# A change to a kernel

A Trainium2 kernel in raw Bass. Each change is traced through the code before it is run; then its result is given, and at the end why.

## The inputs

The reference program's inputs, by name, type and shape:

~~~text
L0_attn_hidden_states: float32 [4, 256, 512]
L0_attn_Wqkv: float32 [512, 544]
L0_attn_Wo: float32 [512, 512]
L0_ffn_router_w: float32 [512, 16]
L0_ffn_router_b: float32 [16]
L0_ffn_router_bias: float32 [16]
L0_ffn_ew1: float32 [16, 512, 128]
L0_ffn_eb1: float32 [16, 128]
L0_ffn_ew2: float32 [16, 512, 128]
L0_ffn_eb2: float32 [16, 128]
L0_ffn_ew3: float32 [16, 128, 512]
L0_ffn_eb3: float32 [16, 512]
L0_ffn_sw1: float32 [512, 256]
L0_ffn_sb1: float32 [256]
L0_ffn_sw2: float32 [512, 256]
L0_ffn_sb2: float32 [256]
L0_ffn_sw3: float32 [256, 512]
L0_ffn_sb3: float32 [512]
~~~

## The kernel

This version passes the check below. Parts that the changes do not touch are left out, as marked.

~~~python
from contextlib import ExitStack
import numpy as np
import concourse.bass as bass
from concourse import mybir
# ... lines 5 to 10 stand in the diff
AX_X = mybir.AxisListType.X
ds = bass.ds
P = 128
BATCH, SEQ, DIM = 4, 256, 512
TOKENS = BATCH * SEQ
NT = TOKENS // P
KC = DIM // P
E, GROUPS, INTER = 16, 4, 128
SHARED = 256
CHOICES = 2
JOBS = CHOICES * TOKENS // P + E - 1
JOBS_LEAST = CHOICES * TOKENS // P
ROWS_Y = CHOICES * TOKENS
EG = 4
FIRST = 6
# ... lines 26 to 32 stand in the diff
EARLY = 2
JP = 32
# ... lines 35 to 40 stand in the diff
STEP = 16
STEPS = P // STEP - 1
SPREAD = len(QPART)
# ... lines 44 to 46 left out
GPART = (0, 0, 0, 1, 1, 2)
EPART = (0, 1, 2, 0, 1, 0)
GROWS = len(GPART) * (E + 1)
C_ID, C_IOTA, C_PIDX, C_ROW, C_PART, C_JOIN, C_END = 0, 128, 256, 257, 273, 275, 307
B_UP, B_ONE, B_ID, B_MASK, B_SEL, B_END = 0, 128, 256, 384, 512, 1024
def bf16_parts(a):
    parts, rest = [], a.astype(np.float64)
    for _ in range(3):
        bits = rest.astype(np.float32).view(np.uint32)
        bits = (bits + 0x7FFF + ((bits >> 16) & 1)) & np.uint32(0xFFFF0000)
        part = bits.astype(np.uint32).view(np.float32)
        parts.append(part)
        rest = rest - part
    return np.stack(parts)
def shape_constants():
    i = np.arange(P)
    const_f = np.zeros((P, C_END), np.float32)
# ... lines 64 to 70 stand in the diff
        const_f[0:GROWS, C_PART + n] = part > n
    const_b = np.zeros((P, B_END), np.float32)
    const_b[:, B_UP:B_UP + P] = i[:, None] < i[None, :]
    const_b[:, B_ONE:B_ONE + P] = 1.0
    const_b[:, B_ID:B_ID + P] = np.eye(P)
    const_b[:, B_MASK:B_MASK + P] = np.where(i[None, :] <= i[:, None], 0.0, NEG)
    for c in range(4):
        const_b[:, B_SEL + c * P:B_SEL + (c + 1) * P] = i[:, None] == (i // 32 * 32 + 2 * c + i % 2)[None, :]
    slopes = (2.0 ** (-2.0 ** (-(np.log2(HEADS) - 3)))) ** np.arange(1, HEADS + 1, dtype=np.float64)
    slopes = slopes.astype(np.float32).astype(np.float64)
    pos = np.arange(SEQ, dtype=np.float64)
    rows_q = np.concatenate([
        np.broadcast_to(bf16_parts(slopes)[:, :, None], (3, HEADS, SEQ)),
        bf16_parts(-slopes[:, None] * pos[None, :])])
    at = np.arange(SEQ)
    steps = [(t, n) for t in range(QT) for n in range(1, STEPS + 1)]
    step_q = np.stack([np.where((at // P == t) & (at % P // STEP < n), NEG, 0.0) for t, n in steps])
    step_k = np.stack([(at // P == t) & (at % P // STEP == n) for t, n in steps])
    rows_q = np.concatenate([rows_q, np.broadcast_to(step_q[:, None, :], (len(steps), HEADS, SEQ))]).astype(np.float32)
    rows_k = np.concatenate([np.tile(pos, (3, 1)), np.ones((3, SEQ)), step_k, np.ones((3, SEQ))])
    rows_k = np.repeat(rows_k[:, None, :], BATCH, 1).astype(np.float32)
    return {"const_f": const_f, "const_b": const_b, "rows_q": np.ascontiguousarray(rows_q), "rows_k": rows_k}
def build(nc, x_in, wqkv_in, wo_in, rw_in, rb_in, rbias_in, ew1, eb1, ew2, eb2, ew3, eb3,
          sw1, sb1, sw2, sb2, sw3, sb3, const_f, const_b, rows_q, rows_k, out):
    with ExitStack() as ctx:
# ... lines 96 to 98 left out
        def sem(name):
            if name not in sems:
                sems[name] = ctx.enter_context(nc.semaphore(name))
            return sems[name]
        xn_dram = nc.dram_tensor("xn_dram", (TOKENS, DIM), F32).ap()
        y_dram = nc.dram_tensor("y_dram", (ROWS_Y, DIM), F32).ap()
# ... lines 105 to 114 left out
        sw3s = turns2[:, 0:SHARED // P * DIM].rearrange("p (c d) -> p c d", d=DIM)
        wo = turns2[:].rearrange("p (c d) -> p c d", d=DIM)
        xg_first = turns2[:, SHARED // P * DIM:].rearrange("p (c d) -> p c d", d=DIM)
        rw = sb("rw", [P, KC, 2 * E])
        cf = sb("cf", [P, C_END])
# ... lines 120 to 123 left out
        shb = sb("shb", [P, 2, SHARED // P])
        e3x = sb("e3x", [GROWS, DIM], BF16)
# ... lines 126 to 129 left out
        hv = sb("hv", [P, NT, CHOICES])
# ... lines 131 to 133 left out
        ident = cf[:, C_ID:C_ID + P]
        iota = cf[:, C_IOTA:C_IOTA + P]
# ... lines 136 to 138 left out
        mask = cb[:, None, B_MASK:B_MASK + P].to_broadcast([P, 2, P])
        WORDS = 16640
        arena = sb("arena", [P, WORDS])
# ... lines 142 to 148 stand in the diff
                assert used[kind] <= WORDS, (kind, used[kind])
            v = arena[0:shape[0], at:at + words]
            if dt != F32:
                v = v.bitcast(dt)
            if len(shape) == 2:
                return v
            names = "abcd"[:len(shape) - 1]
            return v.rearrange(f"p ({' '.join(names)}) -> p {' '.join(names)}",
                               **{c: s for c, s in zip(names, shape[1:])})
        xn = view("ffn", [P, NT, DIM])
        yg = view("ffn", [P, NT, CHOICES, DIM], at=0)
        xnT = view("ffn", [P, NT, KC, P])
        sg = view("ffn", [P, 2, SHARED])
        hh = view("ffn", [P, 2, SHARED])
        hT = view("ffn", [P, 2, SHARED])
        gateT = view("ffn", [GROWS, NT, P], BF16)
# ... lines 165 to 167 left out
        rowu = view("ffn", [P, JP], U32)
        rowl = view("ffn", [P, LAST], U32)
        listu = view("ffn", [P, JP], U32)
# ... lines 171 to 183 stand in the diff
        gtop = view("ffn", [P, NT, 8])
        gidx = view("ffn", [P, NT, 8], U32)
        etop = view("ffn", [P, NT, 8])
# ... lines 187 to 189 left out
        keep2 = view("ffn", [P, NT, GROUPS])
        oh = view("ffn", [P, CHOICES, NT, E])
        taken = view("ffn", [P, NT, E], BF16)
# ... lines 193 to 205 stand in the diff
        jex = view("ffn", [1, JP], I32)
        jm = view("ffn", [1, 1], I32)
        later = view("ffn", [1, E // EG - 1])
        need = view("ffn", [1, E // EG - 1], I32)
# ... lines 210 to 218 left out
        sums = (view("att", [P, SEQ], at=kp_at), view("att", [P, SEQ], at=used["att"]))
# ... lines 220 to 228 left out
        xaT = (xaT0, view("att", [P, KC, SEQ], at=pr_at))
        rb = view("att", [P, 2, SEQ], at=pr_at + KC * SEQ)
        qp = view("att", [P, 3, KC, SEQ], BF16, at=pr_at + 2 * 3 * 2 * P)
        def pr_blocks(par, pair):
            return pr[:, par, pair, :].rearrange("p (n h q) -> p n h q", n=3, h=2)
        ps = ctx.enter_context(nc.psum_tensor("ps", [P, 8, 512], F32))
        PS_GU, PS_HT, PS_Y, PS_XT, PS_MISC = 0, 2, 3, 5, 7
# ... lines 236 to 245 stand in the diff
        e3t = xgT[0:GROWS, 1].rearrange("p c q -> p (c q)")
        block = ctx.enter_context(nc.Block())
        LN = tuple(range(QT * b, QT * (b + 1)) for b in range(BATCH))
        ITEMS = (0, 1, 2, None, 3)
        K_RUNS = ((0, 3), (3, 2), (5, 1))
        FIRST_COUNTS = ((1, 2),) * 8 + ((2, 2),) * 2
        def first_heads(b, n):
            i = len(ITEMS) * (b - 2) + n
            at = sum(c for counts in FIRST_COUNTS[:i] for c in counts)
            half = at + FIRST_COUNTS[i][0]
            return range(at, half), range(half, half + FIRST_COUNTS[i][1])
# ... lines 257 to 277 left out
        def ffn_sp(f):
# ... lines 279 to 281 left out
            if f == 1:
                nc.sync.wait_ge(sem("a_wo"), NT)
                nc.sync.dma_start(sw3s, sw3.rearrange("(c p) d -> p c d", p=P)).then_inc(sem("wo_in"), 16)
# ... lines 285 to 298 left out
            def y_rows(tiles):
                for t in tiles:
                    nc.sync.dma_start(yg[:, t], y_dram.rearrange("(c n) d -> n c d", c=CHOICES)[t * P:(t + 1) * P]).then_inc(sem(f"yg{t}"), 16)
# ... lines 302 to 308 left out
            if f == 0:
                nc.sync.wait_ge(sem("s_z"), NT)
                for g in range(2):
                    nc.sync.dma_start(wo[g::2], wo_in.rearrange("(c g p) n -> g p c n", g=2, p=P // 2)[g]).then_inc(sem("wo_in"), 16)
        def att_sp():
            sp = nc.sync
            def outs(b, items=range(len(ITEMS))):
                for n in items:
                    c = ITEMS[n]
                    sp.wait_ge(sem("parts"), len(ITEMS) * b + n + 1)
                    if c is None:
                        for at, count in K_RUNS:
                            sp.dma_start(k_dram[b, :, at:at + count], kp[:, 0:count]).then_inc(sem("k_out"), 16)
# ... lines 322 to 425 left out
        def bias_parts():
# ... lines 427 to 429 left out
            done = [0]
            def link(ins):
                done[0] += 1
                ins.then_inc(sem("e3"), 1)
                pool.wait_ge(sem("e3"), done[0])
            for n in range(2):
                link(pool.tensor_copy(e3x[:], e3f))
                link(pool.tensor_scalar(e3t, e3x[:], cf[0:GROWS, C_PART + n:C_PART + n + 1], None, ALU.mult))
                link(pool.tensor_tensor(e3f, e3f, e3t, ALU.subtract))
# ... lines 439 to 458 stand in the diff
            nc.gpsimd.tensor_tensor(rstd[:, at], varE[:, at], neghalf[:, at], ALU.pow).then_inc(sem("rstd"), 1)
        def ffn_pool(f):
            pool = nc.gpsimd
            if f == 0:
                for n in range(BATCH):
                    ln_rstd(0, n)
# ... lines 465 to 470 stand in the diff
            pool.wait_ge(sem("list"), f + 1)
            def gather(j):
# ... lines 473 to 477 left out
            def scatter(rows, buf, done):
                pool.indirect_dma_start(y_dram, bass.IndirectOffsetOnAxis(ap=rows, axis=0), ysb[:, buf, :], None,
                                        bounds_check=ROWS_Y - 1, oob_is_err=False).then_inc(sem(done), 16)
            def scatter_known(j):
                pool.wait_ge(sem(f"y_sb{f}"), j + 1)
                scatter(rowu[:, j:j + 1], j % 2, f"y_out{f}_{j % 2}")
# ... lines 484 to 488 left out
            for i in range(JOBS_LEAST // 2 + 1, JOBS // 2 + 1):
                with pool.If_lt(pool.to_reg(i - 1 - AHEAD), pool.to_reg(rest)):
# ... lines 491 to 494 left out
            for k, done in enumerate(last):
                pool.wait_ge(sem("rowl"), f + 1)
                pool.wait_ge(sem(f"y_sb{f}"), done)
# ... lines 498 to 505 left out
        def att_pool():
            pool = nc.gpsimd
            def parts(b, n):
                c, i = ITEMS[n], len(ITEMS) * b + n
                r, low = (rb[:, i % 2], qp[:, :, c, :]) if c is not None else (rb[0:HD, i % 2], kp)
                pool.wait_ge(sem("rest"), i + 1)
                pool.tensor_copy(low[:, 1, :], r).then_inc(sem("part"), 1)
                pool.wait_ge(sem("part"), i + 1)
                pool.tensor_tensor(low[:, 2, :], r, low[:, 1, :], ALU.subtract).then_inc(sem("parts"), 1)
            done = [0]
            def link(ins):
                done[0] += 1
                ins.then_inc(sem("pool_chain"), 1)
                pool.wait_ge(sem("pool_chain"), done[0])
            def maxima_parts(b, half):
# ... lines 521 to 527 left out
                pool.tensor_tensor(mp[:, 2, :], mr[:], mp[:, 1, :], ALU.subtract).then_inc(sem("m_parts"), 1)
# ... lines 529 to 560 left out
            def inverse_low():
                pool.tensor_tensor(inverse[:, 2], rest_of, inverse[:, 1], ALU.subtract).then_inc(sem("inverse"), 1)
# ... lines 563 to 588 left out
        def xn_bank(f, t):
            return (PS_XT, PS_XT + 1, PS_Y, PS_Y + 1)[t % 4] if f == 0 else PS_S + t % 2
        def xnT_copy(f, t):
            nc.scalar.wait_ge(sem("xt"), NT * f + t + 1)
            nc.scalar.copy(xnT[:, t].rearrange("p c q -> p (c q)"), ps[:, xn_bank(f, t), :]).then_inc(sem("xnT"), 1)
        def ffn_act(f):
            act = nc.scalar
            def shared_silu(t):
# ... lines 597 to 599 left out
                act.activation(sg[:, t % 2, :], ps[:, PS_GU + t % 2, 0:SHARED], ACT.Silu, bias=shb[:, 0, t % 2:t % 2 + 1]).then_inc(sem("s_silu"), 1)
# ... lines 601 to 612 left out
            act.copy(lgT[:], ps[:, PS_XT, 0:2 * P]).then_inc(sem("lgT"), 1)
            act.wait_ge(sem("lg"), f + 1)
# ... lines 615 to 626 stand in the diff
            act.wait_ge(sem("jex"), f + 1)
            rest = act.value_load(jm[:], min_val=JOBS_LEAST // 2 - AHEAD, max_val=JOBS // 2 - AHEAD)
            first = [expert(j) for j in range(3)]
# ... lines 630 to 637 stand in the diff
            def gather_copy(j, par):
                act.wait_ge(sem(f"xgt{f}"), j + 1)
                act.copy(xgT[:, par].rearrange("p c q -> p (c q)"), ps[:, PS_XT + par, :]).then_inc(sem(f"xgT{f}"), 1)
            def silu(j, par):
                act.wait_ge(sem(f"gu{f}"), j + 1)
                act.activation(sg[:, par, 0:INTER], ps[:, PS_GU + par, 0:P], ACT.Silu, bias=ebj[:, 0, ds(j, 1)]).then_inc(sem(f"silu{f}"), 1)
            def weights_copy(j, par, e):
# ... lines 645 to 652 stand in the diff
            gather_copy(1, 1)
            act.wait_ge(sem("ebj"), f + 1)
# ... lines 655 to 674 left out
            shared(FIRST, NT)
        def att_act():
            act = nc.scalar
            def xa_copy(b, tiles):
# ... lines 679 to 685 left out
            def item(b, n):
# ... lines 687 to 692 left out
                else:
                    if c == 2:
# ... lines 695 to 697 left out
                        act.copy(kvp[:], ps[:, PS_A, 0:SEQ]).then_inc(sem("kvp"), 1)
# ... lines 699 to 701 left out
                    act.copy(qp[:, 0, c, :], ps[:, PS_ST + c, 0:SEQ]).then_inc(sem("q1"), 1)
            def outputs(n):
# ... lines 704 to 706 left out
                if n % 2 == 0:
                    if b >= 2 and c == 0:
                        act.wait_ge(sem("a_wo"), QT * (b - 1))
                    act.copy(aT[b % 2][:, c, :], ps[:, PS_O, 0:SEQ]).then_inc(sem("oT"), 1)
                else:
                    if p >= 1:
                        act.wait_ge(sem(f"odd_in{(p - 1) % 2}"), 32 * ((p - 1) // 2 + 1))
                    act.copy(odd[:], ps[:, PS_O, 0:SEQ]).then_inc(sem("oT"), 1)
# ... lines 715 to 720 left out
            def inverse_high(b):
# ... lines 722 to 724 left out
                act.copy(inverse[:, 0], sums[b % 2]).then_inc(sem("inv_high"), 1)
# ... lines 726 to 768 left out
        def _(act):
            act.dma_start(cf[:], const_f).then_inc(sem("cf_in"), 16)
# ... lines 771 to 773 left out
            act.dma_start(sw12[:, :, 0:SHARED], sw1.rearrange("(c p) f -> p c f", p=P)).then_inc(sem("sw_in"), 16)
            act.dma_start(sw12[:, :, SHARED:], sw2.rearrange("(c p) f -> p c f", p=P)).then_inc(sem("sw_in"), 16)
            act.dma_start(sw3s[:], sw3.rearrange("(c p) d -> p c d", p=P)).then_inc(sem("sw3_in"), 16)
# ... lines 777 to 786 left out
        def ln_stats(f, n):
# ... lines 788 to 796 left out
            at = slice(LN[n][0], LN[n][-1] + 1)
            dve.tensor_scalar(varE[:, at], mv[:, at, 1], EPS, None, ALU.add).then_inc(sem("var"), 1)
        def ln_shift(n):
            dve = nc.vector
            at = slice(LN[n][0], LN[n][-1] + 1)
            dve.wait_ge(sem("rstd"), n + 1)
            dve.scalar_tensor_tensor(out=varE[:, at], in0=mv[:, at, 0], scalar=-1.0, in1=rstd[:, at],
                                     op0=ALU.mult, op1=ALU.mult).then_inc(sem("shift"), 1)
        def ln_rows(f, t):
            dve = nc.vector
            dve.wait_ge(sem("rstd"), BATCH * f + t // QT + 1)
            dve.tensor_scalar(xn[:, t, :], x[:, t, :], mv[:, t, 0:1], rstd[:, t:t + 1],
                              ALU.subtract, ALU.mult).then_inc(sem("xn"), 1)
        def ffn_dve(f):
# ... lines 811 to 813 left out
            def link(ins):
                count[0] += 1
                ins.then_inc(chain, 1)
                dve.wait_ge(chain, count[0])
            def shared_h(t):
                dve.wait_ge(sem("s_silu"), NT * f + t + 1)
# ... lines 820 to 826 stand in the diff
            if f == 0:
                ln_sums(0)
# ... lines 829 to 844 left out
            else:
# ... lines 846 to 848 left out
                shared_h(0)
                shared_h(1)
            def logits():
# ... lines 852 to 858 left out
                dve.tensor_tensor(lg[:], lg[:], bc(red[:, :, None], [P, NT, E]), ALU.subtract).then_inc(sem("lg"), 1)
# ... lines 860 to 865 left out
            def groups(between):
# ... lines 867 to 874 left out
                between()
                link(dve.tensor_copy(idxf[:], gidx[:, :, 0:2]))
                iota4 = bc(iota[:, None, 0:GROUPS], [P, NT, GROUPS])
                dve.tensor_tensor(keep[:], iota4, bc(idxf[:, :, 0:1], [P, NT, GROUPS]), ALU.is_equal)
                link(dve.tensor_tensor(keep2[:], iota4, bc(idxf[:, :, 1:2], [P, NT, GROUPS]), ALU.is_equal))
                link(dve.tensor_tensor(keep[:], keep[:], keep2[:], ALU.add))
                link(dve.tensor_scalar(keep[:], keep[:], -NEG, NEG, ALU.mult, ALU.add))
                link(dve.tensor_tensor(t16[:].rearrange("p t (g j) -> p t g j", g=GROUPS),
                                       sc[:].rearrange("p t (g j) -> p t g j", g=GROUPS),
                                       bc(keep[:, :, :, None], [P, NT, GROUPS, E // GROUPS]), ALU.add))
            def experts():
                for t in range(NT):
                    ins = dve.max(etop[:, t, :], t16[:, t, :])
                link(ins)
                for t in range(NT):
                    ins = dve.max_index(eidx[:, t, :], etop[:, t, :], t16[:, t, :])
                link(ins)
                link(dve.tensor_copy(idxf[:], eidx[:, :, 0:2]))
                dve.tensor_scalar(hv[:], etop[:, :, 0:CHOICES], 0.5, None, ALU.mult)
                iota16 = bc(iota[:, None, 0:E], [P, NT, E])
# ... lines 895 to 951 stand in the diff
            def shared_x(t):
                dve.wait_ge(sem("s_z"), NT * f + t + 1)
                dve.scalar_tensor_tensor(out=x[:, t, :], in0=ps[:, z_bank(t), :], scalar=0.5, in1=x[:, t, :],
# ... lines 955 to 973 stand in the diff
            if f == 0:
                shared_h(1)
            experts()
# ... lines 977 to 1000 stand in the diff
                                         op0=ALU.add, op1=ALU.mult).then_inc(sem(f"h{f}"), 1)
            def rows_out(j, par, first=False):
# ... lines 1003 to 1005 left out
                dve.tensor_copy(ysb[:, par, :], ps[:, PS_Y + par, :]).then_inc(sem(f"y_sb{f}"), 1)
            def last_rows_out(j, par):
                dve.wait_ge(sem(f"y{f}"), j + 1)
                dve.tensor_copy(ysb[:, 2, :], ps[:, PS_Y + par, :]).then_inc(sem(f"y_sb{f}"), 1)
# ... lines 1010 to 1012 left out
            rest = dve.value_load(jm[:], min_val=JOBS_LEAST // 2 - AHEAD, max_val=JOBS // 2 - AHEAD)
            dve.tensor_copy(rowl[:], rowu[:, ds(2 * rest, LAST)]).then_inc(sem("rowl"), 1)
# ... lines 1015 to 1024 left out
                rows_out(2 * i + 3, 1)
                gated(2 * i + 5, 1)
                rows_out(2 * i + 4, 0)
# ... lines 1028 to 1034 stand in the diff
                    pairs_x(t)
                shared_h(7)
                for t in range(2, 5):
                    pairs_x(t)
                shared_x(6)
                pairs_x(5)
                shared_x(7)
                pairs_x(6)
                pairs_x(7)
            return pairs_x, shared_h, shared_x
# ... lines 1045 to 1049 left out
        def att_stats(b):
# ... lines 1051 to 1056 left out
            dve.tensor_scalar(varE[:, 2 * b:2 * b + 2], mv[:, 2 * b:2 * b + 2, 1], EPS, None, ALU.add).then_inc(sem("a_var"), 1)
        def att_norm(b):
# ... lines 1059 to 1062 left out
            for q in range(QT):
                t = QT * b + q
                dve.tensor_scalar(xa[b % 2][:, q, :], x[:, t, :], mv[:, t, 0:1], rstd[:, t:t + 1],
                                  ALU.subtract, ALU.mult).then_inc(sem("a_xn"), 1)
        def att_dve(pairs_x, shared_h, shared_x):
            dve = nc.vector
            link = link_a
            def rest(b, n):
# ... lines 1071 to 1073 left out
                if c is None:
                    dve.wait_ge(sem("k1"), b + 1)
                    dve.scalar_tensor_tensor(out=rb[0:HD, i % 2], in0=ps[0:HD, PS_A, 0:SEQ], scalar=HD ** -0.5, in1=kp[:, 0, :],
                                             op0=ALU.mult, op1=ALU.subtract).then_inc(sem("rest"), 1)
                else:
                    dve.wait_ge(sem("q1"), KC * b + c + 1)
                    dve.tensor_tensor(rb[:, i % 2], ps[:, PS_ST + c, 0:SEQ], qp[:, 0, c, :], ALU.subtract).then_inc(sem("rest"), 1)
# ... lines 1081 to 1083 left out
            def maxima(b, h, bank):
# ... lines 1085 to 1087 left out
                dve.tensor_reduce(m3[:, h // (HEADS // 2), :, h % (HEADS // 2)], ps[:, bank, 0:3 * P].rearrange("p (n k) -> p n k", n=3),
                                  AX_X, ALU.max).then_inc(sem("s_max"), 1)
# ... lines 1090 to 1098 left out
            def invert_half(b, half):
# ... lines 1100 to 1103 left out
                at = sums[b % 2][:, half * P:(half + 1) * P]
                dve.reciprocal(at, at).then_inc(sem("a_inv"), 1)
            def split(b):
# ... lines 1107 to 1109 left out
                dve.tensor_tensor(inverse[:, 2], rest_of, inverse[:, 1], ALU.subtract).then_inc(sem("inverse"), 1)
            def normalise(b, half):
                dve.wait_ge(sem("inverted"), 2 * b + half + 1)
                two = aT[b % 2][:, 2 * half:2 * half + 2].rearrange("p c t -> p (c t)")
                dve.tensor_tensor(two, ps[:, inverse_bank(b, half), :], two, ALU.mult).then_inc(sem("normed"), 1)
            def normalise_last(c):
# ... lines 1116 to 1121 left out
                dve.tensor_tensor(aT[b % 2][:, c, :], aT[b % 2][:, c, :], s, ALU.mult).then_inc(sem("normed_last"), 1)
            def residual(b, t):
                dve.wait_ge(sem("a_wo"), QT * b + t + 1)
                at = QT * b + t
                dve.tensor_tensor(x[:, at, :], ps[:, at_bank(b, t), :], x[:, at, :], ALU.add).then_inc(sem("att_x"), 1)
# ... lines 1127 to 1250 left out
        def shared_up(f, t, parts=(0, 1)):
            pe = nc.tensor
            pair, half = t // 2, t % 2
            if t >= 2:
                pe.wait_ge(sem("s_h"), NT * f + t - 1)
            for part in parts:
                cols = slice(part * SHARED + half * P, part * SHARED + half * P + P)
                o = ps[:, PS_GU + half, part * SHARED:(part + 1) * SHARED].rearrange("p (t q) -> p t q", t=2)
                for c in range(KC):
                    ins = pe.matmul(o, sw12[:, c, cols], xnT[:, 2 * pair:2 * pair + 2, c, :], start=(c == 0), stop=(c == KC - 1))
            if 1 in parts:
                ins.then_inc(sem("s_gu"), 1)
        def ffn_pe(f):
# ... lines 1264 to 1267 left out
            else:
                for t in LN[-1]:
                    xn_turn(f, t)
                shared_up(1, 1, (1,))
# ... lines 1272 to 1275 left out
            for c in range(KC):
                for j in range(NT // 2):
                    for t in range(2):
                        ins = pe.matmul(ps[32 * j:32 * j + 32, PS_XT, t * P:(t + 1) * P], rw[:, c, :], xnT[:, 2 * j + t, c, :],
                                        start=(c == 0 and t == 0), stop=(c == KC - 1), skip_group_check=True)
            ins.then_inc(sem("lt"), 1)
            def logits():
                pe.wait_ge(sem("lgT"), f + 1)
                for t in range(2):
                    ins = pe.transpose(ps[:, PS_MISC, t * P:(t + 1) * P], lgT[:, t * P:(t + 1) * P], ident)
                ins.then_inc(sem("logit"), 1)
# ... lines 1287 to 1304 stand in the diff
                for t in range(NT - 1):
                    n = NT - 1 - t
                    pe.matmul(ps_rank[:, t + 1:, :], ones, bc(taken[:, t:t + 1, :], [P, n, E]), start=False, stop=True,
                              skip_group_check=True)
                for t in range(NT):
                    ins = pe.matmul(ps_count, ones, taken[:, t, :], start=(t == 0), stop=(t == NT - 1))
# ... lines 1311 to 1364 stand in the diff
                pe.wait_ge(sem(f"xg{f}_{j if first else par}"), n)
                rows = xg_first if first else xg
                for c in range(KC):
                    ins = pe.transpose(ps[:, PS_XT + par, c * P:(c + 1) * P], rows[:, par, c * P:(c + 1) * P], ident)
# ... lines 1369 to 1371 left out
            def up(j, par, before=None):
                pe.wait_ge(sem(f"xgT{f}"), j + 1)
                pe.wait_ge(sem(f"wj{f}"), j + 1)
                if before is not None:
                    pe.wait_ge(sem(f"h{f}"), before)
# ... lines 1377 to 1380 left out
                ins.then_inc(sem(f"gu{f}"), 1)
            def down(j, par, e, before=None):
                pe.wait_ge(sem(f"h{f}"), j + 1)
# ... lines 1384 to 1397 stand in the diff
            down(1, 1, expert(1))
            turn(4, 0, 32)
            up(3, 1, 2)
# ... lines 1401 to 1408 left out
                up(2 * i + 5, 1, 2 * i + 4)
                down(2 * i + 4, 0, e4, 2 * i + 3)
# ... lines 1411 to 1422 stand in the diff
            pe = nc.tensor
            pe.wait_ge(sem("s_x"), NT - 2)
            join = cf[:, C_JOIN:C_JOIN + 2 * HD]
# ... lines 1426 to 1432 left out
            def q_product(b, c, chunks=range(KC)):
                if 0 in chunks:
                    pe.wait_ge(sem("a_xaT"), QT * (b + 1))
                    if b == 0 and c == 2:
                        pe.wait_ge(sem("s_x"), NT)
                    if b >= 1:
                        pe.wait_ge(sem("rest"), len(ITEMS) * (b - 1) + ITEMS.index(c) + 1)
                for k in chunks:
                    ins = pe.matmul(ps[:, PS_ST + c, 0:SEQ], wq[:, k, c * P:(c + 1) * P], xaT[b % 2][:, k, :], start=(k == 0), stop=(k == KC - 1))
                if KC - 1 in chunks:
                    ins.then_inc(sem("a_q"), 1)
            def kv_product(b):
                if b >= 1:
                    pe.wait_ge(sem("v_in"), b)
                    pe.wait_ge(sem("rest"), len(ITEMS) * (b - 1) + ITEMS.index(None) + 1)
                pe.wait_ge(sem("a_xaT"), QT * (b + 1))
                for k in range(KC):
                    ins = pe.matmul(ps[32 * k:32 * k + 32, PS_A, 0:SEQ], wkv[:, k, :], xaT[b % 2][:, k, :], start=True, stop=True,
                                    skip_group_check=True)
# ... lines 1452 to 1461 left out
            def scores(b, h, bank):
# ... lines 1463 to 1472 left out
                pe.matmul(o[:, P:3 * P], qside[0:R_MAX, p, h, P:2 * P], kT[0:R_MAX, b, :], start=False, stop=True,
                          skip_group_check=True).then_inc(sem("s_done"), 1)
# ... lines 1475 to 1560 left out
            pe.wait_ge(sem("rest"), len(ITEMS) * BATCH)
            for b in range(BATCH):
                more = b + 1 < BATCH
                for q in range(HEADS // 4):
# ... lines 1565 to 1567 left out
                    if (b, q) == (1, 1):
                        pe.wait_ge(sem("wo_in"), 32)
# ... lines 1570 to 1662 left out
~~~

## The check

Each version is built for the chip and then run in the instruction-level simulator with its race detector on. The run must end, and the outputs must be finite and agree with the reference within bounds. A version can fail by a data race, a semaphore race, a deadlock, NaN or inf, wrong values, a read of memory that it has not written, or a refusal by the build. The simulator fills memory that was never written with NaN and refuses most reads of bytes that still belong to an earlier tile.

## Change 1, to the kernel above

~~~diff
--- before.py
+++ after.py
@@ -5,6 +5,7 @@
 from concourse.alu_op_type import AluOpType as ALU
 F32 = mybir.dt.float32
 BF16 = mybir.dt.bfloat16
+F16 = mybir.dt.float16
 I32 = mybir.dt.int32
 U32 = mybir.dt.uint32
 ACT = mybir.ActivationFunctionType
@@ -26,7 +27,7 @@
 AHEAD = 2
 LEAD = 5
 LAST = LEAD
-BIASED = 3
+OPEN = 3
 DVE_TURNED = 7
 ACT_ROWS = (2, 3)
 LN_AT = (None, None, 4, 3)
@@ -35,6 +36,7 @@
 HEADS, HD = 32, 16
 QT = SEQ // P
 NEG = -1e30
+TO_P = 1.5 * P * 2.0 ** 23
 EPS = 1e-5
 QPART = (0, 0, 0, 1, 1, 2)
 KPART = (0, 1, 2, 0, 1, 0)
@@ -64,7 +66,7 @@
     const_f[:, C_ID:C_ID + P] = np.eye(P)
     const_f[:, C_IOTA:C_IOTA + P] = i[None, :]
     const_f[:, C_PIDX] = i
-    const_f[:, C_ROW:C_ROW + CHOICES * NT] = (np.arange(CHOICES * NT) * P - ROWS_Y)[None, :]
+    const_f[:, C_ROW:C_ROW + CHOICES * NT] = (np.arange(CHOICES * NT) * P - ROWS_Y)[None, :] + i[:, None]
     const_f[:, C_JOIN:C_JOIN + 2 * HD] = i[:, None] % (2 * HD) == np.arange(2 * HD)[None, :]
     part = np.concatenate([np.repeat(EPART, E), EPART])
     for n in range(2):
@@ -142,7 +144,7 @@
         used = {"ffn": 0, "att": 0}
         def view(kind, shape, dt=F32, at=None):
             n = int(np.prod(shape[1:]))
-            words = n if dt != BF16 else (n + 1) // 2
+            words = n if dt not in (BF16, F16) else (n + 1) // 2
             if at is None:
                 at = used[kind]
                 used[kind] += words
@@ -171,13 +173,13 @@
         xg_at = used["ffn"]
         xg = view("ffn", [P, 2, DIM])
         xgT = view("ffn", [P, 2, KC, P])
-        onehot_p = view("ffn", [P, CHOICES * NT, P], BF16, at=xg_at)
-        onehot_j = view("ffn", [P, CHOICES * NT, 2, JP], BF16, at=xg_at + CHOICES * NT * P // 2)
+        onehot_p = view("ffn", [P, CHOICES * NT, P], F16, at=xg_at)
+        onehot_j = view("ffn", [P, 2, CHOICES * NT, JP], F16, at=xg_at + CHOICES * NT * P // 2)
         jcmp = view("ffn", [E, JP, E], at=xg_at + CHOICES * NT * P // 2 + CHOICES * NT * JP)
         ysb = view("ffn", [P, 3, DIM])
         lgT = view("ffn", [P, 2 * P])
-        lg = view("ffn", [P, NT, E])
-        sc = view("ffn", [P, NT, E])
+        places = view("ffn", [P, CHOICES, NT, E])
+        lg, sc = places[:, 0], places[:, 1]
         t16 = view("ffn", [P, NT, E])
         red = view("ffn", [P, NT])
         gm8 = view("ffn", [P, NT, 8])
@@ -193,13 +195,9 @@
         gate = view("ffn", [P, NT, E])
         grest = view("ffn", [P, NT, E])
         gparts = view("ffn", [P, NT, GROWS], BF16)
-        cnt = view("ffn", [P, 4, E])
-        cnti = view("ffn", [P, E], I32)
-        slot = view("ffn", [P, CHOICES, NT])
-        sloti = view("ffn", [P, CHOICES, NT], I32)
-        sji = view("ffn", [P, 2, CHOICES * NT], I32)
+        ends = view("ffn", [P, 2, 2 * E])
+        slot = view("ffn", [P, CHOICES * NT])
         sjf = view("ffn", [P, 2, CHOICES * NT])
-        listf = view("ffn", [P, JP])
         jexf = view("ffn", [E, JP])
         of_job = view("ffn", [E, JP])
         ebj = view("ffn", [P, 2, JP])
@@ -236,10 +234,10 @@
         ps_logit = ps[:, PS_MISC, 0:256].rearrange("p (c j e) -> p j c e", c=2, j=NT // 2)[:, :, :, 0:E]
         ps_rank = ps[:, PS_MISC, 256:384].rearrange("p (t e) -> p t e", e=E)
         ps_count = ps[:, PS_MISC, 384:384 + E]
-        ps_list = ps[:, PS_MISC, 416:416 + 2 * JP]
+        ps_list = ps[:, PS_MISC, 416:416 + JP]
         PS_ST, PS_S, PS_O, PS_A = 0, 4, 6, 7
         def z_bank(t):
-            return PS_HT if t == 7 else PS_Y + t % 2
+            return PS_HT if t in (OPEN - 1, NT - 1) else PS_Y + t % 2
         def bc(ap, shape):
             return ap.to_broadcast(shape)
         e3f = xgT[0:GROWS, 0].rearrange("p c q -> p (c q)")
@@ -439,20 +437,29 @@
             link(pool.tensor_copy(e3x[:], e3f))
         def gate_parts(f):
             pool = nc.gpsimd
-            done = [4 * f]
+            done = [7 * f]
             def link(ins):
                 done[0] += 1
                 ins.then_inc(sem("gparts"), 1)
                 pool.wait_ge(sem("gparts"), done[0])
             def part(n, count=1):
                 return gparts[:, :, n * E:(n + count) * E].rearrange("p t (n e) -> p t n e", e=E)
-            pool.wait_ge(sem("gate"), f + 1)
+            pool.wait_ge(sem("taken"), f + 1)
+            link(pool.tensor_tensor(grest[:], oh[:, 1], bc(etop[:, :, 1:2], [P, NT, E]), ALU.mult))
+            link(pool.tensor_tensor(gate[:], oh[:, 0], bc(etop[:, :, 0:1], [P, NT, E]), ALU.mult))
+            link(pool.tensor_tensor(gate[:], gate[:], grest[:], ALU.add))
             for n in range(len(GPART)):
                 pool.memset(gparts[:, :, len(GPART) * E + n], 1.0 if GPART[n] == 0 else 0.0)
             link(pool.tensor_copy(part(0, 3), bc(gate[:, :, None, :], [P, NT, 3, E])))
             link(pool.tensor_tensor(grest[:], gate[:], part(0)[:, :, 0, :], ALU.subtract))
             link(pool.tensor_copy(part(3, 2), bc(grest[:, :, None, :], [P, NT, 2, E])))
             link(pool.tensor_tensor(part(5)[:, :, 0, :], grest[:], part(3)[:, :, 0, :], ALU.subtract))
+        def row_values(f):
+            pool = nc.gpsimd
+            n = CHOICES * NT
+            pool.wait_ge(sem("onehot_j"), f + 1)
+            pool.tensor_tensor(onehot_j[:, 1], onehot_j[:, 0], bc(cf[:, C_ROW:C_ROW + n, None], [P, n, JP]),
+                               ALU.mult).then_inc(sem("row_values"), 1)
         def ln_rstd(f, n):
             nc.gpsimd.wait_ge(sem("var"), BATCH * f + n + 1)
             at = slice(LN[n][0], LN[n][-1] + 1)
@@ -465,6 +472,7 @@
                 pool.dma_start(cb[:], const_b).then_inc(sem("cb_in"), 16)
                 bias_parts()
             gate_parts(f)
+            row_values(f)
             pool.wait_ge(sem("jex"), f + 1)
             rest = pool.value_load(jm[:], min_val=JOBS_LEAST // 2 - AHEAD, max_val=JOBS // 2 - AHEAD)
             pool.wait_ge(sem("xn_out"), 16 * NT * f + 16 * NT)
@@ -615,12 +623,14 @@
             act.activation(t16[:].rearrange("p t e -> p (t e)"), lg[:].rearrange("p t e -> p (t e)"), ACT.Exp).then_inc(sem("rexp"), 1)
             def shared(first, last):
                 for t in range(first, last):
-                    if t == 4 + f:
-                        for n in range(2):
-                            act.wait_ge(sem("gt"), 2 * f + n + 1)
-                            act.copy(gateT[:, 4 * n:4 * n + 4, :].rearrange("e t q -> e (t q)"), ps[0:GROWS, PS_XT + n, :]).then_inc(sem("gateT"), 1)
+                    if (t, f) == (4, 0):
+                        gate_copies()
                     if not (f == 1 and t < EARLY):
                         shared_silu(t)
+            def gate_copies():
+                for n in range(2):
+                    act.wait_ge(sem("gt"), 2 * f + n + 1)
+                    act.copy(gateT[:, 4 * n:4 * n + 4, :].rearrange("e t q -> e (t q)"), ps[0:GROWS, PS_XT + n, :]).then_inc(sem("gateT"), 1)
             def expert(j):
                 return act.value_load(jex[0:1, ds(j, 1)], min_val=0, max_val=E - 1)
             shared(0, FIRST - 1)
@@ -630,8 +640,8 @@
             if f == 0:
                 act.wait_ge(sem("need"), 1)
                 counts = [act.value_load(need[0:1, g - 1:g], min_val=1, max_val=49) for g in range(1, E // EG)]
-            shared(FIRST - 1, FIRST)
             if f == 0:
+                shared(FIRST - 1, FIRST)
                 act.wait_ge(sem("ew_in0"), 48)
                 for g in range(1, E // EG):
                     act.wait_ge(sem(f"ew_in{g}"), counts[g - 1])
@@ -645,8 +655,12 @@
                 if not (type(j) is int and j < 2):
                     act.wait_ge(sem(f"gu{f}"), j - 1)
                 act.copy(wj[:, par].rearrange("p c f -> p (c f)"), w12[:, ds(e, 1)].rearrange("p a c f -> p (a c f)")).then_inc(sem(f"wj{f}"), 1)
+            if f == 1:
+                gate_copies()
             weights_copy(0, 0, first[0])
             weights_copy(1, 1, first[1])
+            if f == 1:
+                shared(FIRST - 1, FIRST)
             act.wait_ge(sem("job_bias"), f + 1)
             act.copy(ebj[:].rearrange("p n j -> p (n j)"), ps[:, PS_HT, 0:2 * JP]).then_inc(sem("ebj"), 1)
             gather_copy(0, 0)
@@ -820,7 +834,7 @@
                 if f == 0 and t == 0:
                     dve.wait_ge(sem("shb_in"), 32)
                 if t >= 4:
-                    dve.wait_ge(sem("s_z"), NT * f + 2 * (t // 2) - 2)
+                    dve.wait_ge(sem("s_down"), NT * f + 2 * (t // 2) - 2)
                 dve.scalar_tensor_tensor(out=hidden[t // 2 % 2][:, t % 2, :], in0=ps[:, PS_GU + t % 2, SHARED:],
                                          scalar=shb[:, 1, t % 2:t % 2 + 1], in1=sg[:, t % 2, :],
                                          op0=ALU.add, op1=ALU.mult).then_inc(sem("s_h"), 1)
@@ -895,57 +909,41 @@
                 dve.tensor_tensor(oh[:, 0], iota16, bc(idxf[:, :, 0:1], [P, NT, E]), ALU.is_equal)
                 link(dve.tensor_tensor(oh[:, 1], iota16, bc(idxf[:, :, 1:2], [P, NT, E]), ALU.is_equal))
                 dve.tensor_tensor(taken[:], oh[:, 0], oh[:, 1], ALU.add).then_inc(sem("taken"), 1)
-            def gates():
-                dve.tensor_tensor(t16[:], oh[:, 1], bc(etop[:, :, 1:2], [P, NT, E]), ALU.mult)
-                link(dve.tensor_tensor(lg[:], oh[:, 0], bc(etop[:, :, 0:1], [P, NT, E]), ALU.mult))
-                dve.tensor_tensor(gate[:], lg[:], t16[:], ALU.add).then_inc(sem("gate"), 1)
             def weights_needed():
                 link(dve.tensor_tensor(later[:], iota[0:1, EG:E:EG], bc(jexf[0:1, 4:5], [1, E // EG - 1]), ALU.is_le))
                 dve.tensor_scalar(need[:], later[:], 48.0, 1.0, ALU.mult, ALU.add).then_inc(sem("need"), 1)
             def slots(between):
                 dve.wait_ge(sem("rank"), f + 1)
+                link(dve.tensor_scalar(ends[:, 0, E:], ps_count, P / 2 - 0.5, TO_P, ALU.add, ALU.add))
+                link(dve.tensor_scalar(ends[:, 0, E:], ends[:, 0, E:], TO_P, 1.0 / P, ALU.subtract, ALU.mult))
+                for k, back in enumerate((1, 2, 4, 8)):
+                    link(dve.tensor_tensor(ends[:, 1 - k % 2, E:], ends[:, k % 2, E:], ends[:, k % 2, E - back:2 * E - back], ALU.add))
+                before = bc(ends[:, 0:1, E - 1:2 * E - 1], [P, NT, E])
+                link(dve.scalar_tensor_tensor(out=t16[:], in0=before, scalar=float(P), in1=ps_rank, op0=ALU.mult, op1=ALU.add))
+                link(dve.tensor_tensor(places[:], oh[:], bc(t16[:, None], [P, CHOICES, NT, E]), ALU.mult))
+                link(dve.tensor_reduce(slot[:], places[:].rearrange("p c t e -> p (c t) e"), AX_X, ALU.add))
+                link(dve.tensor_scalar(sjf[:, 0], slot[:], 0.5 - P / 2, TO_P, ALU.add, ALU.add))
+                link(dve.tensor_scalar(sjf[:, 0], sjf[:, 0], TO_P, 1.0 / P, ALU.subtract, ALU.mult))
+                link(dve.scalar_tensor_tensor(out=sjf[:, 1], in0=sjf[:, 0], scalar=-float(P), in1=slot[:], op0=ALU.mult, op1=ALU.add))
+                between()
                 if f == 0:
                     dve.wait_ge(sem("e3"), 7)
-                link(dve.tensor_scalar(cnti[:], ps_count, float(P - 1), None, ALU.add))
-                link(dve.tensor_scalar(cnti[:], cnti[:], P.bit_length() - 1, None, ALU.arith_shift_right))
-                link(dve.tensor_copy(cnt[:, 0, :], cnti[:]))
-                link(dve.tensor_copy(cnt[:, 1, :], cnti[:]))
-                a, b, s = 1, 2, 1
-                while s < E:
-                    dve.tensor_copy(cnt[:, b, 0:s], cnt[:, a, 0:s])
-                    link(dve.tensor_tensor(cnt[:, b, s:], cnt[:, a, s:], cnt[:, a, 0:E - s], ALU.add))
-                    a, b, s = b, a, 2 * s
-                end = cnt[0:1, a, :]
-                link(dve.tensor_scalar(jm[:], end[:, E - 1:E], float(2 * AHEAD), None, ALU.subtract))
+                n = CHOICES * NT
+                dve.tensor_tensor(onehot_j[:, 0], bc(iota[:, None, 0:JP], [P, n, JP]), bc(sjf[:, 0, :, None], [P, n, JP]),
+                                  ALU.is_equal).then_inc(sem("onehot_j"), 1)
+                dve.tensor_tensor(onehot_p[:], bc(iota[:, None, :], [P, n, P]), bc(sjf[:, 1, :, None], [P, n, P]),
+                                  ALU.is_equal).then_inc(sem("onehot"), 1)
+            def jobs():
+                link(dve.tensor_scalar(jm[:], ends[0:1, 0, 2 * E - 1:], float(2 * AHEAD), None, ALU.subtract))
                 link(dve.tensor_scalar(jm[:], jm[:], 1, None, ALU.arith_shift_right))
-                link(dve.tensor_tensor(jcmp[:], bc(cnt[0:E, a, None, :], [E, JP, E]), bc(iota[0:E, 0:JP, None], [E, JP, E]), ALU.is_le))
+                link(dve.tensor_tensor(jcmp[:], bc(ends[0:E, 0:1, E:], [E, JP, E]), bc(iota[0:E, 0:JP, None], [E, JP, E]), ALU.is_le))
                 link(dve.tensor_reduce(jexf[:], jcmp[:], AX_X, ALU.add))
                 dve.tensor_scalar(jex[:], jexf[0:1, :], float(E - 1), None, ALU.min).then_inc(sem("jex"), 1)
                 if f == 0:
                     weights_needed()
-                link(dve.tensor_tensor(cnt[:, 3, :], cnt[:, a, :], cnt[:, 0, :], ALU.subtract))
-                link(dve.tensor_scalar(cnt[:, 3, :], cnt[:, 3, :], float(P), None, ALU.mult))
-                link(dve.tensor_tensor(t16[:], ps_rank, bc(cnt[:, 3:4, :], [P, NT, E]), ALU.add))
-                for c in range(CHOICES):
-                    ins = dve.tensor_tensor(oh[:, c], oh[:, c], t16[:], ALU.mult)
-                link(ins)
-                link(dve.tensor_reduce(slot[:].rearrange("p c t -> p (c t)"), oh[:].rearrange("p c t e -> p (c t) e"), AX_X, ALU.add))
-                link(dve.tensor_copy(sloti[:], slot[:]))
-                si = sloti[:].rearrange("p c t -> p (c t)")
-                dve.tensor_scalar(sji[:, 0, :], si, P.bit_length() - 1, None, ALU.arith_shift_right)
-                link(dve.tensor_scalar(sji[:, 1, :], si, P - 1, None, ALU.bitwise_and))
-                link(dve.tensor_copy(sjf[:], sji[:]))
-                between()
-                n = CHOICES * NT
-                dve.tensor_tensor(onehot_p[:], bc(iota[:, None, :], [P, n, P]), bc(sjf[:, 1, :, None], [P, n, P]), ALU.is_equal)
-                link(dve.tensor_tensor(onehot_j[:, :, 1, :], bc(iota[:, None, 0:JP], [P, n, JP]), bc(sjf[:, 0, :, None], [P, n, JP]), ALU.is_equal))
-                link(dve.tensor_scalar(onehot_j[:, :, 0, :], onehot_j[:, :, 1, :], cf[:, C_PIDX:C_PIDX + 1], None, ALU.mult))
-                dve.tensor_tensor(onehot_j[:, :, 1, :], onehot_j[:, :, 1, :], bc(cf[:, C_ROW:C_ROW + n, None], [P, n, JP]),
-                                  ALU.mult).then_inc(sem("onehot"), 1)
             def token_list():
                 dve.wait_ge(sem("listed"), f + 1)
-                link(dve.tensor_copy(listf[:], ps_list[:, 0:JP]))
-                link(dve.scalar_tensor_tensor(out=rowu[:], in0=ps_list[:, JP:], scalar=float(ROWS_Y), in1=listf[:], op0=ALU.add, op1=ALU.add))
+                link(dve.tensor_scalar(rowu[:], ps_list, float(ROWS_Y), None, ALU.add))
                 dve.tensor_scalar(listu[:], rowu[:], TOKENS - 1, None, ALU.bitwise_and).then_inc(sem("list"), 1)
             def jobs_of_experts():
                 dve.tensor_scalar(of_job[:], jexf[:], cf[0:E, C_PIDX:C_PIDX + 1], None, ALU.is_equal).then_inc(sem("of_job"), 1)
@@ -955,19 +953,12 @@
                                          op0=ALU.mult, op1=ALU.add).then_inc(sem("s_x"), 1)
             def pairs_x(t):
                 dve.wait_ge(sem(f"yg{t}"), 16 * (f + 1))
-                if t < BIASED:
-                    dve.wait_ge(sem("biased"), BIASED * f + t + 1)
-                else:
-                    dve.wait_ge(sem("s_x"), NT * f + t + 1)
+                dve.wait_ge(sem("s_x"), NT * f + t + 1)
                 link(dve.scalar_tensor_tensor(out=x[:, t, :], in0=yg[:, t, 0, :], scalar=hv[:, t, 0:1], in1=x[:, t, :],
                                               op0=ALU.mult, op1=ALU.add))
                 dve.scalar_tensor_tensor(out=x[:, t, :], in0=yg[:, t, 1, :], scalar=hv[:, t, 1:2], in1=x[:, t, :],
                                          op0=ALU.mult, op1=ALU.add).then_inc(sem("comb"), 1)
-            def biases_x(t):
-                dve.wait_ge(sem("c"), BIASED * f + t + 1)
-                dve.wait_ge(sem("s_x"), NT * f + t + 1)
-                dve.scalar_tensor_tensor(out=x[:, t, :], in0=ps[:, PS_XT + t % 2, :], scalar=0.5, in1=x[:, t, :],
-                                         op0=ALU.mult, op1=ALU.add).then_inc(sem("biased"), 1)
+            dve.memset(ends[:, :, 0:E], 0.0)
             logits()
             scores()
             groups(lambda: None if f == 1 else shared_h(0))
@@ -977,24 +968,17 @@
             shared_h(2)
             if f == 1:
                 shared_h(3)
-            gates()
-            shared_x(0)
+            slots(lambda: None if f == 1 else shared_h(3))
+            jobs()
             if f == 0:
-                slots(lambda: (shared_h(3), shared_x(1)))
                 shared_h(4)
-            else:
-                slots(lambda: (shared_h(4), shared_x(1), shared_x(2)))
-                shared_h(5)
             token_list()
             jobs_of_experts()
-            if f == 0:
-                shared_x(2)
-                shared_h(5)
-            shared_x(3)
-            biases_x(0)
-            biases_x(1)
-            biases_x(2)
-            shared_x(4)
+            if f == 1:
+                shared_h(4)
+            shared_h(5)
+            for t in range(OPEN):
+                shared_x(t)
             def gated(j, par):
                 dve.wait_ge(sem(f"silu{f}"), j + 1)
                 dve.scalar_tensor_tensor(out=hj[:, par, :], in0=ps[:, PS_GU + par, P:2 * P], scalar=ebj[:, 1, ds(j, 1)], in1=sg[:, par, 0:P],
@@ -1028,7 +1012,8 @@
             gated(2 * rest + 4, 0)
             rows_out(2 * rest + 3, 1)
             last_rows_out(2 * rest + 4, 0)
-            shared_x(5)
+            for t in range(OPEN, FIRST):
+                shared_x(t)
             shared_h(6)
             if f == 1:
                 for t in range(2):
@@ -1287,18 +1272,21 @@
             logits()
             if f == 0:
                 pe.wait_ge(sem("sw_in"), 32)
-            def shared_down(t):
-                pe.wait_ge(sem("s_h"), NT * f + 2 * (t // 2) + 2)
-                if t >= 2:
-                    pe.wait_ge(sem("s_x"), NT * f + t - 1)
-                own = t >= BIASED
-                for c in range(SHARED // P):
+            def shared_down(t, chunks=range(SHARED // P)):
+                if 0 in chunks:
+                    pe.wait_ge(sem("s_h"), NT * f + 2 * (t // 2) + 2)
+                    if t >= OPEN + 2:
+                        pe.wait_ge(sem("s_x"), NT * f + t - 1)
+                for c in chunks:
                     ins = pe.matmul(ps[:, z_bank(t), :], hidden[t // 2 % 2][:, c, t % 2 * P:(t % 2 + 1) * P], sw3s[:, c, :],
-                                    start=(c == 0), stop=(c == SHARED // P - 1 and not own))
-                if own:
-                    pe.wait_ge(sem("gateT"), 2 * f + 2)
-                    ins = pe.matmul(ps[:, z_bank(t), :], gateT[:, t, :], e3x[:], start=False, stop=True)
-                ins.then_inc(sem("s_z"), 1)
+                                    start=(c == 0), stop=(c == SHARED // P - 1))
+                if SHARED // P - 1 in chunks:
+                    ins.then_inc(sem("s_down"), 1)
+                    if t >= OPEN:
+                        shared_biases(t)
+            def shared_biases(t):
+                pe.wait_ge(sem("gateT"), 2 * f + 2)
+                pe.matmul(ps[:, z_bank(t), :], gateT[:, t, :], e3x[:], start=False, stop=True, skip_group_check=True).then_inc(sem("s_z"), 1)
             def ranks():
                 pe.wait_ge(sem("taken"), f + 1)
                 pe.matmul(ps_rank, upper, taken[:], start=True, stop=True)
@@ -1311,54 +1299,58 @@
                 ins.then_inc(sem("rank"), 1)
             def listing():
                 pe.wait_ge(sem("onehot"), f + 1)
+                pe.wait_ge(sem("row_values"), f + 1)
                 n = CHOICES * NT
                 for k in range(n):
-                    ins = pe.matmul(ps_list, onehot_p[:, k, :], onehot_j[:, k].rearrange("p a j -> p (a j)"),
+                    ins = pe.matmul(ps_list, onehot_p[:, k, :], onehot_j[:, 1, k, :],
                                     start=(k == 0), stop=(k == n - 1))
                 ins.then_inc(sem("listed"), 1)
             def gates():
-                pe.wait_ge(sem("gparts"), 4 * (f + 1))
+                pe.wait_ge(sem("gparts"), 7 * (f + 1))
                 pe.wait_ge(sem("lgT"), f + 1)
                 for t in range(NT):
                     ins = pe.matmul(ps[0:GROWS, PS_XT + t // 4, (t % 4) * P:(t % 4 + 1) * P], gparts[:, t, :], identb, start=True, stop=True)
                     if t % 4 == 3:
                         ins.then_inc(sem("gt"), 1)
-            def biases(tiles):
-                for t in tiles:
-                    pe.wait_ge(sem("gateT"), 2 * f + 2)
-                    if t >= 2:
-                        pe.wait_ge(sem("biased"), BIASED * f + t - 1)
-                    pe.matmul(ps[:, PS_XT + t % 2, :], gateT[:, t, :], e3x[:], start=True, stop=True).then_inc(sem("c"), 1)
             def job_biases():
                 if f == 0:
                     pe.wait_ge(sem("bias_in"), 32)
                 pe.wait_ge(sem("of_job"), f + 1)
+                pe.wait_ge(sem("s_x"), NT * f + OPEN)
                 for n in range(2):
                     ins = pe.matmul(ps[:, PS_HT, n * JP:(n + 1) * JP], eb[:, n * INTER:(n + 1) * INTER], of_job[:], start=True, stop=True)
                 ins.then_inc(sem("job_bias"), 1)
-            for t in range(FIRST):
-                if not (f == 1 and t < EARLY):
+            if f == 0:
+                for t in range(3):
                     shared_up(f, t)
-                if t == 2 and f == 1:
-                    pe.wait_ge(sem("wo_in"), 48)
-                if t == 4 and f == 1:
-                    gates()
-                if (t, f) == (2, 0):
-                    pe.wait_ge(sem("sw3_in"), 16)
-                    pe.wait_ge(sem("cb_in"), 16)
-                if t >= 2:
-                    shared_down(t - 2)
-                if t == 2 + f:
-                    ranks()
-                if t == 3 and f == 0:
-                    gates()
-                if t == 4 + f:
-                    listing()
-            biases((0, 1))
-            shared_down(4)
+                pe.wait_ge(sem("sw3_in"), 16)
+                pe.wait_ge(sem("cb_in"), 16)
+                shared_down(0)
+                ranks()
+                shared_up(f, 3)
+                gates()
+                shared_down(1)
+                shared_up(f, 4)
+                shared_down(2)
+                listing()
+                shared_up(f, 5)
+            else:
+                shared_up(f, 2)
+                pe.wait_ge(sem("wo_in"), 48)
+                shared_down(0)
+                shared_up(f, 3)
+                shared_down(1, (0,))
+                ranks()
+                shared_down(1, (1,))
+                shared_up(f, 4)
+                gates()
+                shared_down(2)
+                listing()
+                shared_up(f, 5)
+            for t in range(OPEN):
+                shared_biases(t)
             pe.wait_ge(sem("jex"), f + 1)
             rest = pe.value_load(jm[:], min_val=JOBS_LEAST // 2 - AHEAD, max_val=JOBS // 2 - AHEAD)
-            biases((2,))
             job_biases()
             def turn(j, par, n):
                 first = type(j) is int and j in (2, 3)
@@ -1384,14 +1376,12 @@
                 if before is not None:
                     pe.wait_ge(sem(f"y_sb{f}"), before)
                 pe.matmul(ps[:, PS_Y + par, :], hj[:, par, :], w3[:, ds(e, 1), :], start=True, stop=True).then_inc(sem(f"y{f}"), 1)
-            pe.wait_ge(sem("biased"), BIASED * (f + 1))
             turn(0, 0, 16)
             turn(1, 1, 16)
             pe.wait_ge(sem("s_h"), NT * f + FIRST)
             up(0, 0)
             turn(2, 0, 16)
             up(1, 1)
-            pe.wait_ge(sem("s_x"), NT * f + FIRST - 1)
             down(0, 0, expert(0))
             turn(3, 1, 16)
             up(2, 0, 1)
@@ -1411,12 +1401,14 @@
             up(2 * rest + 4, 0, 2 * rest + 3)
             down(2 * rest + 3, 1, expert(2 * rest + 3), 2 * rest + 2)
             down(2 * rest + 4, 0, expert(2 * rest + 4), 2 * rest + 3)
+            pe.wait_ge(sem(f"y_sb{f}"), 2 * rest + 4)
+            shared_down(3)
+            pe.wait_ge(sem(f"y_sb{f}"), 2 * rest + 5)
+            shared_down(4)
+            shared_down(5)
             pe.wait_ge(sem(f"h{f}"), 2 * rest + 5)
-            pe.wait_ge(sem(f"y_sb{f}"), 2 * rest + 4)
-            shared_down(5)
             shared_up(f, 6)
             shared_up(f, 7)
-            pe.wait_ge(sem(f"y_sb{f}"), 2 * rest + 5)
             shared_down(6)
             return shared_down
         def att_pe(shared_down):
~~~

### Trace

1. Hunks in order.
 - Constants: `F16`, `TO_P`, `OPEN` replacing `BIASED`. `C_ROW` gains `+ i[:, None]`. `view` counts F16 as half words.
 - Views: `onehot_p` and `onehot_j` become F16 (`onehot_j` reordered). `places` covers `lg`/`sc`. `ends` replaces `cnt`, `cnti`, `sloti`, `sji`; `listf` goes.
 - PSUM: `ps_list` has 32 columns; `z_bank(2)` is PS_HT.
 - Pool: `gate_parts` computes the gates (7 links); new `row_values`.
 - ACT: `gate_copies` is split out; at f=1 it and two `weights_copy` precede silu 5.
 - DVE: new `slots`/`jobs`/`token_list`, a memset of `ends`, moved `shared_x`; `shared_h` waits on `s_down`.
 - PE: `shared_down` is split from `shared_biases`, the schedule is written out, and tiles 3 to 5 go after the experts.

2. Space and aliases. `onehot_p` is 16·128/2 = 1024 words at `xg_at`. `onehot_j` is 2·16·32/2 = 512 words at +1024. `jcmp` is 32·16 = 512 words at +1536, ending at 2048, the end of xg plus xgT (1024 + 1024). `places` is 256 words, as `lg` plus `sc` were; the other views shrink. At f=0 `onehot_j` lies over `e3f` and `jcmp` over `e3t`. `dve.wait_ge(sem("e3"), 7)` stands before the `onehot_j` write, and `jobs` comes later on DVE. `lg` was last read by ACT's Exp, long before `places`.

3. Is the rounding right? `TO_P` = 1.5·2^30, where the fp32 spacing is 128. For the ceiling, count 0 gives 63.5 and rounds to 0; 1 gives 64.5 and rounds to 128; 128 gives 191.5 and rounds to 128; 129 gives 192.5 and rounds to 256. For the floor, slot 0 gives -63.5 and rounds to 0; 127 gives 63.5 and rounds to 0; 128 gives 64.5 and rounds to 128. No ties occur. VectorE computes in fp32 internally per the Trainium skill's VectorE page, so the trick holds.

4. Scan. k=0 reads half 0 and writes half 1 with back 1; k=1 writes half 0 with back 2; k=2 writes half 1 with back 4; k=3 writes half 0 with back 8. The inclusive sum ends in half 0. Slices `E - back:2 * E - back` start at 15, 14, 12 and 8, inside the zeros written by `dve.memset(ends[:, :, 0:E], 0.0)`. The memset runs in each `ffn_dve(f)`, many linked DVE instructions before the scan. `before` = columns 15..30 is the exclusive sum. Each scan step is linked and out of place.

5. Lists. `C_ROW` values k·128 + i - 2048 run from -2048 to -1, exact in F16's 11-bit significand. Each (p, j) has at most one token, so `ps_list` is a row minus 2048, or 0. Adding 2048 gives the row or 2048; the latter exceeds `bounds_check=ROWS_Y - 1`, and its masked gather index is 0. With k = c·8 + t, the row is c·1024 + t·128 + i, which fits `y_dram`.

6. `row_values` waits `onehot_j` ≥ f+1, raised by the DVE write of half 0; Pool writes half 1 from SBUF only. `listing` waits for both `onehot` and `row_values`. xg and xgT are rewritten only by gathers behind `list`, itself behind `listed`, so the one-hots are no longer in use.

7. `gate_parts` links: grest, gate, gate, copy, subtract, copy, subtract = 7, matching `7 * f` and `7 * (f + 1)`. It waits on `taken`, which follows the linked `etop` and `oh`. Could DVE overwrite `oh` under Pool? The old in-place product is gone; results go to `places`.

8. PE at f=0: up 0, 1, 2; down 0 needs s_h 2, from DVE's `shared_h(0)` inside groups and `shared_h(1)`. Ranks need `taken`, from experts right after. DVE then runs `shared_h(2)` (up 2 already issued) and slots behind `rank`. up 3 needs s_h 2; gates need gparts; up 4 needs s_h 3. down 2 needs s_h 4: `between` runs `shared_h(3)`, whose silu 3 precedes ACT's gate copies. Listing needs the one-hots after that; up 5 needs s_h 4. `shared_h(4)` needs s_down 2 (downs 0 and 1) and silu 4, behind gate copies whose gates are already issued. `shared_h(5)` needs silu 5, behind jex and up 5. No cycle.

9. PE at f=1: up 2, down 0 (s_h 10, from early `shared_h(0)` and `shared_h(1)`), up 3 (10), half of down 1, ranks, the other half, up 4 (11), gates, down 2 (12), listing, up 5. ACT does silu 2, 3 and 4, then waits jex. DVE reaches `jobs` with only `rank` and silus 2 and 3 behind it. Then come gate copies, the weight copies (which skip the `gu` wait for j < 2) and silu 5. DVE calls `shared_h(4)` and `shared_h(5)` after the list, so neither blocks jex. `shared_biases` waits gateT 4, from those copies. This drains as well.

10. Open sums: tiles 0, 1, 2 lie in banks 3, 4, 2 until the bias matmul with `start=False`. The Trainium skill's PSUM page says a `first_mm` clears its whole bank in the quadrants written. Matmuls between go to banks 0 and 1 (up), 5 and 6 (gates) and 7 (ranks, listing); none touches 2 to 4. At f=1 the interleaved ranks use bank 7. The bits survive and the bias adds; `skip_group_check=True` is given.

11. Removed waits. `biased` before `turn(0, 0, 16)` protected PS_XT from the DVE bias read, which is gone. ACT's gateT copies of PS_XT are covered by `shared_biases` waiting `2 * f + 2`. The `s_x` ≥ 5 wait before down 0 guarded PS_Y; now `job_biases` waits `NT * f + OPEN`, so tiles 0 to 2 are read before PS_HT and PS_Y are reused.

12. After the experts: down 3 in bank 4 waits y_sb 2·rest+4 (job 2·rest+3, par 1). Down 4 in bank 3 waits 2·rest+5. Down 5 in bank 4 waits s_x 4, that is tile 3 read; down 6 in bank 3 waits s_x 5, tile 4 read; down 7 in bank 2 waits s_x 6. DVE does `shared_x(3..5)` right after `last_rows_out`, before `shared_h(6)`. `shared_h(6)` and `shared_h(7)` overwrite `hidden[1]` only after s_down 4, so down 3 has read it. up 6 and up 7 follow the `h` wait.

13. Is `hidden[1]` (tiles 2, 3) intact through the expert loop? Formerly down 3 preceded the experts; now it follows them. The definitions of `hidden` and `hj` are left out, so an overlap cannot be shown. Printed expert writes go to `hj`, `sg`, `xgT`, `wj` and `ysb`.

14. `s_z` still counts to NT in tile order and each increment follows its down on PE, so SP's `wo` load still waits for all reads of `sw3s`. `pairs_x` waits `s_x` for its own tile. `jm` is written before `jex`.

15. Weighing: no printed fault. The riskiest access is down 3 reading `hidden[1]` after the experts, closed on the printed side by the `s_down` wait in `shared_h(6)`, with the `hj` placement unseen. Next is the open accumulation in PS_HT, closed by `pe.wait_ge(sem("s_x"), NT * f + OPEN)`. The forecast is a pass.

Verdict before the run: it passes the check (chance of passing: 82 in 100).

### Result

The version passed the check. It also gave the right result on a Trainium2 chip.

## Why change 1 passed

A near version produced NaN or inf:

~~~text
NonfiniteError: y_dram has 16384 nan elements, 12.5%
~~~

From that version to this one:

~~~diff
--- before.py
+++ after.py
@@ -37,5 +37,5 @@
 QT = SEQ // P
 NEG = -1e30
-TO_P = P * 2.0 ** 23
+TO_P = 1.5 * P * 2.0 ** 23
 EPS = 1e-5
 QPART = (0, 0, 0, 1, 1, 2)
~~~

The version holds most narrowly in the floor of `slots`: `link(dve.tensor_scalar(sjf[:, 0], slot[:], 0.5 - P / 2, TO_P, ALU.add, ALU.add))`. For slots 0 to 63 the first sum is negative. With `TO_P = 1.5 * P * 2.0 ** 23` (1.5·2^30) the total stays between 2^30 and 2^31, where fp32 values lie 128 apart, so slot 0 (-63.5) rounds to 0.

The near version's `TO_P = P * 2.0 ** 23` is exactly 2^30, and just below it the spacing is 64. Slots 0 to 31 (-63.5 to -32.5) then round to -64, and `sjf[:, 0]` becomes -0.5. That equals no entry of `iota`, so these slots drop out of the list. Slots 32 to 63 still round to 0. The `y_dram` rows of slots 0 to 31 are never scattered and keep the simulator's NaN.

The message fits: 32 rows of 512 are 16384 elements, and 16384 is 12.5% of 131072, the size of one tile's read in `y_rows`, 2·128·512. That all 32 rows fall in that one read is likely, not printed. The ceiling adds 63.5 to a count of at least 0 and stays above 2^30, so it is unharmed.

The rule is fp32 spacing, applied to the code; the Trainium skill's VectorE page gives fp32 internal compute.

The trace in hindsight. The forecast was right. Step 3 decided it: spacing 128 around 1.5·2^30, with slot 0 at -63.5 rounding to 0, is just what the near version loses. Its values recount correctly, though it does not say that 2^30 alone would fail below the binade edge.

Step 6 is false in "xg and xgT are rewritten only by gathers": `xgT` is written by `act.copy(xgT[:, par]...` in `gather_copy`, after the gather and transposes, so its ordering conclusion stands. The other counts tested, in steps 2, 4, 7, 8, 9 and 12, agree with the code.

Step 13 left open whether `hj` overlaps `hidden[1]`, on left-out lines; the pass settles that no harmful overlap shows in this run.

To carry over. When integer shifts are replaced by adding and subtracting a large fp32 constant, check the spacing on both sides of that constant for every sign of addend; an exact power of two has half the spacing just below it.
